# A change to a kernel

A Trainium2 kernel in Tile for eight cores. Each change is traced through the code before it is run; then its result is given, and at the end why.

## The reference

~~~python
import numpy as np
import jax
import jax.numpy as jnp
def _softmax(x, axis=-1):
    return jax.nn.softmax(x, axis=axis)
def _gelu(x):
    return jax.nn.gelu(x, approximate=True)
def _silu(x):
    return jax.nn.silu(x)
def _sigmoid(x):
    return jax.nn.sigmoid(x)
def _layernorm(x, axis=-1, eps=1e-05):
    m = jnp.mean(x, axis=axis, keepdims=True)
    v = jnp.var(x, axis=axis, keepdims=True)
    return (x - m) / jnp.sqrt(v + eps)
def _scatter_add(tgt, idx, src, axis=0):
    return tgt.at[idx].add(src)
def _segment_sum(src, seg, n):
    return jax.ops.segment_sum(src, seg, n)
kernel_name = 'mk_rec_standalone_d1_rec_r8_8570af'
def setup_float32(seed: int=0):
    np.random.seed(seed)
    _w = jnp.asarray
    def _rec_inputs():
        import jax
        import jax.numpy as jnp
        _rk = jax.random.key(0)
        r_x = -0.000611745 + 1.00059 * jax.random.normal(jax.random.fold_in(_rk, 1), (512, 39, 32), jnp.float32)
        return r_x
    r_x = _rec_inputs()
    def _L0_rec_setup():
        import jax, jax.numpy as jnp
        import numpy as np
        LAYER_SIZE = [200, 200, 200]
        SPLIT_HALF = True
        key = jax.random.key(0)
        ks = jax.random.split(key, 8)
        B, F0, D = (256, 39, 32)
        field_nums = [F0]
        for i, s in enumerate(LAYER_SIZE):
            field_nums.append(s // 2 if SPLIT_HALF and i != len(LAYER_SIZE) - 1 else s)
        inp = {'x': jax.random.normal(ks[0], (B, F0, D), dtype=jnp.float32)}
        for i, s in enumerate(LAYER_SIZE):
            fan_in = field_nums[i] * F0
            scale = float(np.sqrt(6.0 / (fan_in + s)))
            inp[f'W{i}'] = jax.random.uniform(ks[1 + i], (fan_in, s), dtype=jnp.float32, minval=-scale, maxval=scale)
            inp[f'b{i}'] = jnp.zeros((s,), dtype=jnp.float32)
        return inp
    _L0_rec_all = _L0_rec_setup()
    _L0_rec_in = {k: v for k, v in _L0_rec_all.items() if k in ('W0', 'W1', 'W2', 'b0', 'b1', 'b2')}
    del _L0_rec_all
    return {'r_x': r_x, 'L0_rec_W0': _L0_rec_in['W0'], 'L0_rec_W1': _L0_rec_in['W1'], 'L0_rec_W2': _L0_rec_in['W2'], 'L0_rec_b0': _L0_rec_in['b0'], 'L0_rec_b1': _L0_rec_in['b1'], 'L0_rec_b2': _L0_rec_in['b2']}
def reference_float32(r_x, L0_rec_W0, L0_rec_W1, L0_rec_W2, L0_rec_b0, L0_rec_b1, L0_rec_b2):
    import jax
    import jax.numpy as jnp
    def _L0_rec_ref(x, W0, W1, W2, b0, b1, b2):
        import jax, jax.numpy as jnp
        import numpy as np
        LAYER_SIZE = [200, 200, 200]
        SPLIT_HALF = True
        Ws = [W0, W1, W2]
        bs = [b0, b1, b2]
        B, F0, D = x.shape
        hidden = x
        finals = []
        n_layers = len(LAYER_SIZE)
        for i in range(n_layers):
            z = jnp.einsum('bmd,bnd->bmnd', x, hidden).reshape(B, -1, D)
            cur = jnp.einsum('bcd,co->bod', z, Ws[i]) + bs[i][None, :, None]
            cur = jax.nn.relu(cur)
            if SPLIT_HALF and i != n_layers - 1:
                half = LAYER_SIZE[i] // 2
                hidden, direct = (cur[:, :half, :], cur[:, half:, :])
            else:
                direct = cur
                hidden = cur
            finals.append(direct)
        result = jnp.concatenate(finals, axis=1)
        return jnp.sum(result, axis=-1)
    y = _L0_rec_ref(r_x, L0_rec_W0, L0_rec_W1, L0_rec_W2, L0_rec_b0, L0_rec_b1, L0_rec_b2)
    return y
_drawn_inputs = setup_float32
def setup_float32(seed=0):
    import zlib
    import numpy as np
    out = dict(_drawn_inputs(seed))
    spreads = {'L0_rec_b0': (0.0, 0.1), 'L0_rec_b1': (0.0, 0.1), 'L0_rec_b2': (0.0, 0.1)}
    factors = {}
    for name, (base, spread) in spreads.items():
        noise = np.random.default_rng([zlib.crc32(name.encode()), seed]).standard_normal(out[name].shape)
        drawn = base * np.exp(spread * noise) if base else spread * noise
        out[name] = jnp.asarray(drawn.astype(out[name].dtype))
    for name, factor in factors.items():
        out[name] = (out[name] * factor).astype(out[name].dtype)
    return out
def setup_inputs():
    return {k: jnp.asarray(v).astype(jnp.bfloat16) for k, v in setup_float32(0).items()}
def reference(**inputs):
    out = reference_float32(**{k: v.astype(jnp.float32) for k, v in inputs.items()})
    return jax.tree.map(lambda v: v.astype(jnp.bfloat16), out)
~~~

## The kernel

This version passes the check below.

~~~python
from contextlib import ExitStack
import concourse.bass as bass
from concourse import mybir
from concourse.masks import make_identity
BF = mybir.dt.bfloat16
F32 = mybir.dt.float32
MUL = mybir.AluOpType.mult
RELU = mybir.ActivationFunctionType.Relu
NB = 64
T = 512
NG = 4
F = 39
SUB = T // 128
def input_shard_spec():
    return {"r_x": (("core_a", "core_b", "hbm"), None, None)}
def kernel(tc, ins, outs):
    nc = tc.nc
    x, out = ins["r_x"], outs[0]
    W = [ins["L0_rec_W0"], ins["L0_rec_W1"], ins["L0_rec_W2"]]
    B = [ins["L0_rec_b0"], ins["L0_rec_b1"], ins["L0_rec_b2"]]
    xd = nc.dram_tensor("xd", [40, NB * 32], BF)
    hd = [[nc.dram_tensor(f"hd{l}_{g}", [100, T], BF) for g in range(NG)] for l in range(2)]
    with ExitStack() as es:
        con = es.enter_context(tc.tile_pool(name="con", bufs=1))
        zp = es.enter_context(tc.tile_pool(name="zp", bufs=6))
        wk = es.enter_context(tc.tile_pool(name="wk", bufs=4))
        pa = es.enter_context(tc.tile_pool(name="pa", bufs=4, space=bass.MemoryType.PSUM))
        pt = es.enter_context(tc.tile_pool(name="pt", bufs=2, space=bass.MemoryType.PSUM))
        po = es.enter_context(tc.tile_pool(name="po", bufs=1, space=bass.MemoryType.PSUM))
        ident = con.tile([128, 128], BF, name="ident")
        ones4 = con.tile([128, 124], BF, name="ones4")
        XB = con.tile([128, NB * 32], BF, name="XB")
        XA = con.tile([128, 13, NB * 32], BF, name="XA")
        X = con.tile([128, 8, NB * 32], BF, name="X")
        W0 = con.tile([128, 13, 200], BF, name="W0")
        WL = [con.tile([128, 8, 4, 200], BF, name=f"WL{l}") for l in range(2)]
        H = [con.tile([128, 4, T], BF, name=f"H{i}") for i in range(3)]
        osum = po.tile([64, 400], F32, name="osum")
        make_identity(nc, ident[:])
        nc.gpsimd.memset(ones4[:], 0.0)
        for c in range(4):
            nc.gpsimd.memset(ones4[32 * c:32 * c + 32, 60 + c:61 + c], 1.0)
        nc.gpsimd.memset(XB[96:128, :], 1.0)
        nc.gpsimd.memset(XA[96:128, 0, :], 1.0)
        nc.gpsimd.memset(X[96:128, 7, :], 1.0)
        for i in range(3):
            nc.gpsimd.memset(H[i][96:128, :, :], 1.0)
        for l in range(2):
            nc.gpsimd.memset(WL[l][96:128, 7, :, :], 0.0)
        nc.sync.dma_start(xd[0:F, :].rearrange("m (b d) -> m b d", d=32), x.rearrange("b m d -> m b d"))
        def load_XA(t0, t1):
            for mm in range(3):
                nc.sync.dma_start(XB[F * mm:F * mm + F, t0:t1], xd[0:F, t0:t1])
            for mm in range(3):
                nc.sync.dma_start(
                    XA[F * mm:F * mm + F, :, t0:t1],
                    xd[mm:F:3, t0:t1].rearrange("c (o t) -> o c t", o=1).to_broadcast([F, 13, t1 - t0]))
        def load_X(t0, t1):
            for r in range(5):
                nj = 8 if r < 4 else 7
                nc.sync.dma_start(
                    X[25 * r:25 * r + 25, 0:nj, t0:t1],
                    xd[r:F:5, t0:t1].rearrange("c (o t) -> o c t", o=1).to_broadcast([25, nj, t1 - t0]))
        def load_W(l, j0, j1):
            w = W[l + 1]
            for j in range(j0, j1):
                nr = 5 if j < 7 else 4
                nc.scalar.dma_start(
                    WL[l][0:25 * nr, j, :, :],
                    w[500 * j:500 * j + 100 * nr, :].rearrange("(p i) o -> p i o", i=4))
            if j1 == 8:
                nc.scalar.dma_start(WL[l][125:126, 7, 3, :], B[l + 1].rearrange("(a o) -> a o", a=1))
        nc.scalar.dma_start(W0[0:117, :, :], W[0].rearrange("(k p) o -> p k o", p=117))
        nc.scalar.dma_start(W0[117:118, 0, :], B[0].rearrange("(a o) -> a o", a=1))
        load_XA(0, T)
        load_XA(T, 2 * T)
        load_X(0, T)
        load_W(0, 0, 8)
        load_XA(2 * T, 4 * T)
        load_X(T, 4 * T)
        load_W(1, 0, 8)
        first = [True]
        def accs():
            return [pa.tile([128, 2, 200], F32, name="acc", tag="acc") for _ in range(SUB // 2)]
        def mm4(acc, ztile, K, wap, k, nk):
            for s in range(SUB):
                nc.tensor.matmul(
                    acc[s // 2][:, s % 2, :], ztile[0:K, s * 128:(s + 1) * 128], wap,
                    start=(k == 0 and s % 2 == 0), stop=(k == nk - 1), skip_group_check=True)
        def finish(l, g, acc, last):
            rr = []
            for a in range(SUB // 2):
                r = wk.tile([128, 2, 200], BF, name="r", tag="r")
                nc.scalar.activation(r[:], acc[a][:], RELU)
                rr.append(r)
            if l < 2:
                tp = pt.tile([128, T], BF, name="tp", tag="tp")
                for s in range(SUB):
                    nc.tensor.transpose(tp[0:100, s * 128:(s + 1) * 128], rr[s // 2][:, s % 2, 0:100], ident[:])
                ht = wk.tile([128, T], BF, name="ht", tag="ht")
                nc.scalar.activation(ht[0:100, :], tp[0:100, :], mybir.ActivationFunctionType.Copy)
                nc.sync.dma_start(hd[l][g][:, :], ht[0:100, :])
            lo, w = (100, 100) if l < 2 else (0, 200)
            for s in range(SUB):
                gs = g * SUB + s
                nc.tensor.matmul(
                    osum[:, 100 * l:100 * l + w], ones4[:, 60 - 4 * gs:124 - 4 * gs],
                    rr[s // 2][:, s % 2, lo:200], start=first[0], stop=(last and s == SUB - 1),
                    skip_group_check=True)
                first[0] = False
            if l < 2:
                Hb = H[hcnt[0] % 3]
                hcnt[0] += 1
                for r in range(5):
                    nc.sync.dma_start(Hb[25 * r:25 * r + 25, :, :], hd[l][g].rearrange("(q i) t -> q i t", i=4))
                hcur[(l, g)] = Hb
        hcnt = [0]
        hcur = {}
        def layer0(g):
            acc = accs()
            t0 = g * T
            for c in range(13):
                z = zp.tile([128, T], BF, name="z0", tag="z0")
                K = 118 if c == 0 else 117
                nc.vector.tensor_tensor(z[0:K, :], XA[0:K, c, t0:t0 + T], XB[0:K, t0:t0 + T], MUL)
                mm4(acc, z, K, W0[0:K, c, :], c, 13)
            finish(0, g, acc, False)
        def layer(l, g):
            acc = accs()
            t0 = g * T
            Hb = hcur[(l - 1, g)]
            for j in range(8):
                P = 125 if j < 7 else 126
                z = zp.tile([128, 4, T], BF, name="z", tag="z")
                nc.vector.tensor_tensor(
                    z[0:P], X[0:P, j:j + 1, t0:t0 + T].to_broadcast([P, 4, T]), Hb[0:P], MUL)
                for i in range(4):
                    K = 125 if j < 7 else (100 if i < 3 else 126)
                    mm4(acc, z[:, i, :], K, WL[l - 1][0:K, j, i, :], 4 * j + i, 32)
            finish(l, g, acc, l == 2 and g == NG - 1)
        order = [(0, 0), (0, 1), (1, 0), (0, 2), (1, 1), (2, 0), (0, 3), (1, 2), (2, 1), (1, 3), (2, 2), (2, 3)]
        for l, g in order:
            if l == 0:
                layer0(g)
            else:
                layer(l, g)
        mine = con.tile([64, 400], BF, name="mine")
        every = con.tile([64, 8, 400], BF, name="every")
        nc.vector.tensor_copy(mine[:], osum[:])
        with tc.collective(replica_groups=[list(range(8))], shared_outs=[every[:]], sems=1) as cc:
            (recv,) = cc.sems
            inc = cc.remote_dma_broadcast_einops(every[:], mine[:], remote_sem=recv, repeat="R p f -> S p R f")
            cc.wait_inc(recv, inc, acquire=[every[:]])
        nc.sync.dma_start(out.rearrange("(r p) f -> p r f", r=8), every[:])
~~~

## The check

Each version is built for the chip and then run in the instruction-level simulator with its race detector on. The run must end, and the outputs must be finite and agree with the reference within bounds. A version can fail by a data race, a semaphore race, a deadlock, NaN or inf, wrong values, a read of memory that it has not written, or a refusal by the build. The simulator fills memory that was never written with NaN and refuses most reads of bytes that still belong to an earlier tile. Tile gives a tile its slot at its first write; tiles of one tag take their slots in the order in which the code first writes them, while other ready work may be reordered; a deadlock over slots is found when the kernel is built.

## Change 1, to the kernel above

~~~diff
--- before.py
+++ after.py
@@ -1,83 +1,134 @@
 from contextlib import ExitStack
+import ml_dtypes
+import numpy as np
 import concourse.bass as bass
 from concourse import mybir
 from concourse.masks import make_identity
 BF = mybir.dt.bfloat16
 F32 = mybir.dt.float32
 MUL = mybir.AluOpType.mult
+ADD = mybir.AluOpType.add
 RELU = mybir.ActivationFunctionType.Relu
+COPY = mybir.ActivationFunctionType.Copy
 NB = 64
 T = 512
 NG = 4
 F = 39
 SUB = T // 128
+NSEL = 2
 def input_shard_spec():
     return {"r_x": (("core_a", "core_b", "hbm"), None, None)}
+def l0_tables():
+    sel = np.zeros((F, 7, 117), np.float32)
+    msk = np.zeros((117, 20), np.float32)
+    for p in range(117):
+        mm, n = divmod(p, F)
+        pi = n // 3
+        for t in range(7):
+            ina = t <= pi <= t + 6
+            c = t if ina else (7 + t if t < 6 else 7 + pi)
+            sel[3 * c + mm, t, p] = 1.0
+            v = 0.5 if c == pi else 1.0
+            if ina:
+                msk[p, t] = v
+            elif t < 6:
+                msk[p, 7 + t] = v
+            else:
+                msk[p, 13 + pi] = v
+    return sel.reshape(F, 7 * 117).astype(ml_dtypes.bfloat16), msk
 def kernel(tc, ins, outs):
     nc = tc.nc
     x, out = ins["r_x"], outs[0]
     W = [ins["L0_rec_W0"], ins["L0_rec_W1"], ins["L0_rec_W2"]]
     B = [ins["L0_rec_b0"], ins["L0_rec_b1"], ins["L0_rec_b2"]]
-    xd = nc.dram_tensor("xd", [40, NB * 32], BF)
+    NT_ = NB * 32
+    xd = nc.dram_tensor("xd", [40, NT_], BF)
     hd = [[nc.dram_tensor(f"hd{l}_{g}", [100, T], BF) for g in range(NG)] for l in range(2)]
+    sel_np, msk_np = l0_tables()
+    selc = nc.inline_tensor(sel_np, "selc")
+    mskc = nc.inline_tensor(msk_np, "mskc")
     with ExitStack() as es:
         con = es.enter_context(tc.tile_pool(name="con", bufs=1))
         zp = es.enter_context(tc.tile_pool(name="zp", bufs=6))
+        z0p = es.enter_context(tc.tile_pool(name="z0p", bufs=8))
         wk = es.enter_context(tc.tile_pool(name="wk", bufs=4))
         pa = es.enter_context(tc.tile_pool(name="pa", bufs=4, space=bass.MemoryType.PSUM))
-        pt = es.enter_context(tc.tile_pool(name="pt", bufs=2, space=bass.MemoryType.PSUM))
+        pt = es.enter_context(tc.tile_pool(name="pt", bufs=3, space=bass.MemoryType.PSUM))
         po = es.enter_context(tc.tile_pool(name="po", bufs=1, space=bass.MemoryType.PSUM))
         ident = con.tile([128, 128], BF, name="ident")
         ones4 = con.tile([128, 124], BF, name="ones4")
-        XB = con.tile([128, NB * 32], BF, name="XB")
-        XA = con.tile([128, 13, NB * 32], BF, name="XA")
-        X = con.tile([128, 8, NB * 32], BF, name="X")
-        W0 = con.tile([128, 13, 200], BF, name="W0")
+        sel = con.tile([F, 7 * 117], BF, name="sel")
+        msk = con.tile([117, 20], F32, name="msk")
+        XA = con.tile([128, NT_], BF, name="XA")
+        XA0 = con.tile([128, NSEL * T], BF, name="XA0")
+        XB = con.tile([128, 7, NT_ - NSEL * T], BF, name="XB")
+        X = con.tile([128, 8, NT_], BF, name="X")
+        WN = con.tile([117, 13, 200], BF, name="WN")
+        WT = con.tile([117, 13, 200], BF, name="WT")
+        WE = con.tile([117, 6, 200], BF, name="WE")
+        W0 = con.tile([128, 7, 200], BF, name="W0")
         WL = [con.tile([128, 8, 4, 200], BF, name=f"WL{l}") for l in range(2)]
         H = [con.tile([128, 4, T], BF, name=f"H{i}") for i in range(3)]
         osum = po.tile([64, 400], F32, name="osum")
+        tg = NSEL * T
+        nbg = tg // 32
+        for mm in range(3):
+            nc.sync.dma_start(XA0[F * mm:F * mm + F, :].rearrange("m (b d) -> m b d", d=32),
+                              x[0:nbg].rearrange("b m d -> m b d"))
+        nc.scalar.dma_start(sel[:], selc[:, :])
+        nc.scalar.dma_start(msk[:], mskc[:, :])
+        w0 = W[0].rearrange("(c p) o -> p c o", p=117)
+        w0t = W[0].rearrange("(n c m) o -> m n c o", n=F, m=3)
+        for c0, c1 in ((0, 3), (7, 10), (3, 7), (10, 13)):
+            nc.sync.dma_start(WN[:, c0:c1, :], w0[:, c0:c1, :])
+            for mm in range(3):
+                (nc.scalar if mm < 2 else nc.sync).dma_start(WT[F * mm:F * mm + F, c0:c1, :], w0t[mm, :, c0:c1, :])
+        nc.scalar.dma_start(W0[117:118, 0, :], B[0].rearrange("(a o) -> a o", a=1))
         make_identity(nc, ident[:])
         nc.gpsimd.memset(ones4[:], 0.0)
         for c in range(4):
             nc.gpsimd.memset(ones4[32 * c:32 * c + 32, 60 + c:61 + c], 1.0)
-        nc.gpsimd.memset(XB[96:128, :], 1.0)
-        nc.gpsimd.memset(XA[96:128, 0, :], 1.0)
-        nc.gpsimd.memset(X[96:128, 7, :], 1.0)
         for i in range(3):
             nc.gpsimd.memset(H[i][96:128, :, :], 1.0)
         for l in range(2):
             nc.gpsimd.memset(WL[l][96:128, 7, :, :], 0.0)
+        nc.gpsimd.memset(XA[96:128, tg:], 1.0)
+        nc.gpsimd.memset(XB[96:128, 0, :], 1.0)
+        nc.gpsimd.memset(X[96:128, 7, :], 1.0)
         nc.sync.dma_start(xd[0:F, :].rearrange("m (b d) -> m b d", d=32), x.rearrange("b m d -> m b d"))
-        def load_XA(t0, t1):
-            for mm in range(3):
-                nc.sync.dma_start(XB[F * mm:F * mm + F, t0:t1], xd[0:F, t0:t1])
-            for mm in range(3):
-                nc.sync.dma_start(
-                    XA[F * mm:F * mm + F, :, t0:t1],
-                    xd[mm:F:3, t0:t1].rearrange("c (o t) -> o c t", o=1).to_broadcast([F, 13, t1 - t0]))
+        def bc(ap, n, reps):
+            return ap.rearrange("c (o t) -> o c t", o=1).to_broadcast([n, ap.shape[0], ap.shape[1]])
         def load_X(t0, t1):
             for r in range(5):
                 nj = 8 if r < 4 else 7
-                nc.sync.dma_start(
-                    X[25 * r:25 * r + 25, 0:nj, t0:t1],
-                    xd[r:F:5, t0:t1].rearrange("c (o t) -> o c t", o=1).to_broadcast([25, nj, t1 - t0]))
+                nc.sync.dma_start(X[25 * r:25 * r + 25, 0:nj, t0:t1], bc(xd[r:F:5, t0:t1], 25, nj))
         def load_W(l, j0, j1):
             w = W[l + 1]
             for j in range(j0, j1):
                 nr = 5 if j < 7 else 4
-                nc.scalar.dma_start(
+                nc.sync.dma_start(
                     WL[l][0:25 * nr, j, :, :],
                     w[500 * j:500 * j + 100 * nr, :].rearrange("(p i) o -> p i o", i=4))
             if j1 == 8:
-                nc.scalar.dma_start(WL[l][125:126, 7, 3, :], B[l + 1].rearrange("(a o) -> a o", a=1))
-        nc.scalar.dma_start(W0[0:117, :, :], W[0].rearrange("(k p) o -> p k o", p=117))
-        nc.scalar.dma_start(W0[117:118, 0, :], B[0].rearrange("(a o) -> a o", a=1))
-        load_XA(0, T)
-        load_XA(T, 2 * T)
+                nc.sync.dma_start(WL[l][125:126, 7, 3, :], B[l + 1].rearrange("(a o) -> a o", a=1))
+        def load_XB():
+            t0 = tg
+            for mm in range(3):
+                nc.sync.dma_start(XA[F * mm:F * mm + F, t0:], xd[0:F, t0:])
+                nc.sync.dma_start(XB[F * mm:F * mm + F, 0:6, :], bc(xd[21 + mm:F:3, t0:], F, 6))
+            for mm in range(3):
+                for t in range(7):
+                    nc.sync.dma_start(
+                        XB[F * mm + 3 * t:F * mm + 3 * t + 21, t, :],
+                        xd[3 * t + mm:3 * t + mm + 1, t0:].to_broadcast([21, NT_ - t0]))
+                nc.sync.dma_start(
+                    XB[F * mm:F * mm + 18, 6, :],
+                    xd[21 + mm:F:3, t0:].rearrange("c (o t) -> c o t", o=1).to_broadcast([6, 3, NT_ - t0]))
         load_X(0, T)
         load_W(0, 0, 8)
-        load_XA(2 * T, 4 * T)
-        load_X(T, 4 * T)
+        load_XB()
+        load_X(T, 2 * T)
+        load_X(2 * T, 4 * T)
         load_W(1, 0, 8)
         first = [True]
         def accs():
@@ -87,6 +138,8 @@
                 nc.tensor.matmul(
                     acc[s // 2][:, s % 2, :], ztile[0:K, s * 128:(s + 1) * 128], wap,
                     start=(k == 0 and s % 2 == 0), stop=(k == nk - 1), skip_group_check=True)
+        hcnt = [0]
+        hcur = {}
         def finish(l, g, acc, last):
             rr = []
             for a in range(SUB // 2):
@@ -98,7 +151,7 @@
                 for s in range(SUB):
                     nc.tensor.transpose(tp[0:100, s * 128:(s + 1) * 128], rr[s // 2][:, s % 2, 0:100], ident[:])
                 ht = wk.tile([128, T], BF, name="ht", tag="ht")
-                nc.scalar.activation(ht[0:100, :], tp[0:100, :], mybir.ActivationFunctionType.Copy)
+                nc.scalar.activation(ht[0:100, :], tp[0:100, :], COPY)
                 nc.sync.dma_start(hd[l][g][:, :], ht[0:100, :])
             lo, w = (100, 100) if l < 2 else (0, 200)
             for s in range(SUB):
@@ -114,16 +167,38 @@
                 for r in range(5):
                     nc.sync.dma_start(Hb[25 * r:25 * r + 25, :, :], hd[l][g].rearrange("(q i) t -> q i t", i=4))
                 hcur[(l, g)] = Hb
-        hcnt = [0]
-        hcur = {}
-        def layer0(g):
+        def z_sel(g):
+            zs = []
+            for t in range(7):
+                ps = pt.tile([128, T], F32, name="ps", tag="tp")
+                nc.tensor.matmul(ps[0:117, :], sel[:, 117 * t:117 * t + 117], XA0[0:F, g * T:(g + 1) * T],
+                                 start=True, stop=True)
+                z = z0p.tile([128, T], BF, name="z0", tag="z0")
+                if t == 0:
+                    nc.vector.memset(z[96:128, :], 1.0)
+                nc.vector.tensor_tensor(z[0:117, :], XA0[0:117, g * T:(g + 1) * T], ps[0:117, :], MUL)
+                zs.append(z)
+            return zs
+        def fold():
+            for c0, c1 in ((0, 3), (7, 10), (3, 7), (10, 13)):
+                nc.vector.tensor_tensor(WN[:, c0:c1, :], WN[:, c0:c1, :], WT[:, c0:c1, :], ADD)
+            for t in range(7):
+                nc.scalar.activation(WE[:, t, :] if t < 6 else W0[0:117, 6, :], WN[:, t, :], COPY, scale=msk[:, t:t + 1])
+            for t in range(6):
+                nc.vector.scalar_tensor_tensor(W0[0:117, t, :], WN[:, 7 + t, :], msk[:, 7 + t:8 + t], WE[:, t, :], MUL, ADD)
+            for t in range(6):
+                nc.vector.scalar_tensor_tensor(W0[0:117, 6, :], WN[:, 7 + t, :], msk[:, 13 + t:14 + t], W0[0:117, 6, :], MUL, ADD)
+        def layer0(g, zs=None):
             acc = accs()
-            t0 = g * T
-            for c in range(13):
-                z = zp.tile([128, T], BF, name="z0", tag="z0")
+            t0 = (g - NSEL) * T
+            for c in range(7):
                 K = 118 if c == 0 else 117
-                nc.vector.tensor_tensor(z[0:K, :], XA[0:K, c, t0:t0 + T], XB[0:K, t0:t0 + T], MUL)
-                mm4(acc, z, K, W0[0:K, c, :], c, 13)
+                if zs is not None:
+                    z = zs[c]
+                else:
+                    z = z0p.tile([128, T], BF, name="z0", tag="z0")
+                    nc.vector.tensor_tensor(z[0:K, :], XB[0:K, c, t0:t0 + T], XA[0:K, g * T:(g + 1) * T], MUL)
+                mm4(acc, z, K, W0[0:K, c, :], c, 7)
             finish(0, g, acc, False)
         def layer(l, g):
             acc = accs()
@@ -138,7 +213,11 @@
                     K = 125 if j < 7 else (100 if i < 3 else 126)
                     mm4(acc, z[:, i, :], K, WL[l - 1][0:K, j, i, :], 4 * j + i, 32)
             finish(l, g, acc, l == 2 and g == NG - 1)
-        order = [(0, 0), (0, 1), (1, 0), (0, 2), (1, 1), (2, 0), (0, 3), (1, 2), (2, 1), (1, 3), (2, 2), (2, 3)]
+        zs = z_sel(0)
+        fold()
+        layer0(0, zs)
+        layer0(1, z_sel(1))
+        order = [(0, 2), (0, 3), (1, 0), (1, 1), (2, 0), (1, 2), (2, 1), (1, 3), (2, 2), (2, 3)]
         for l, g in order:
             if l == 0:
                 layer0(g)
~~~

### Trace

1. The hunks in order.
 - Imports, `NSEL = 2`, `l0_tables()`: host tables `sel` [39, 819] and `msk` [117, 20].
 - Pools: new `z0p` with 8 slots; `pt` goes from 2 to 3 banks.
 - Tiles: `sel`, `msk`, `XA0`, `WN`, `WT`, `WE` added; `XA`, `XB`, `W0` reshaped. `H` stays a list of three.
 - Loads: `XA0` comes directly from `x`, `WN` and `WT` from W0; `load_XB` replaces `load_XA`; `load_W` moves to the sync queue.
 - `hcnt` and `hcur` move above `finish`.
 - `z_sel`, `fold` and a 7-step `layer0`.
 - `order`: all four layer-0 groups now run before (1,0).

2. Is the folded algebra complete? Write a for the smaller and b for the larger block of three fields, 0 to 12. With `t <= pi <= t + 6`, c = t gives a from 0 to 6 with b − a at most 6. For t < 6 the other partitions use c = 7 + t: `pi` ≥ c covers pairs with both blocks at least 7, and `pi` ≤ c − 8 covers differences of 8 or more. At t = 6, `pi` from 0 to 5 uses c = 7 + `pi`, the difference 7. Every unordered pair occurs once. Where c equals `pi`, both ordered products are present and the weight is 0.5. The table is exact.

3. Do the folded weights match? `WN[39mm+n, c]` is the W0 row (3c+mm)·39+n. `w0t` splits rows as n·39+3c+m, so `WT` is its transpose. `fold` adds them, then takes columns 0 to 5 by `msk[:, t]` into `WE`, column 6 into `W0`, adds column 7+t by `msk[:, 7+t]`, and for t = 6 adds column 7+t by `msk[:, 13+t]`, nonzero only where `pi` equals t. The largest mask column is 18 of 20. Only one term is nonzero per partition, so the repeated bf16 adds into `W0[0:117, 6, :]` lose nothing. Values hold.

4. Are the operands legal? In `z_sel` the matmul has K = 39, M = 117, N = 512: one fp32 bank of 2048 bytes. The product reads one SBUF tensor and one PSUM tensor, and the Trainium skill's PSUM page permits one PSUM tensor input per VectorE instruction. The `fold` operands all start at partition 0, so no two SBUF inputs lie in different quadrants. A [117,1] `scale` on ScalarE is a per-partition pointer operand. PSUM banks: 4 + 3 + 1 = 8, exactly full. SBUF shrinks, since the old `XA` of 53,248 bytes becomes 4096 and `XB` takes 14,336.

5. Who writes the constant row 117 and the new tiles? In `z_sel(0)`, t = 0 does `nc.vector.memset(z[96:128, :], 1.0)` and then writes 0:117, so row 117 stays 1. For g = 2 and 3, `XA[96:128, tg:]` and `XB[96:128, 0, :]` are set to 1 and the loads stop at row 116. The bias is loaded at `W0[117:118, 0, :]`, which `fold` leaves alone. `XA` is read only from column 1024, where it is loaded; `XB` uses `t0 = (g - NSEL) * T`, 0 and 512. No unwritten byte is read.

6. Does `load_XB` place the selected rows? Columns 0 to 5 first get field 21+mm+3t on all 39 rows, then the 21 rows from 3t get field 3t+mm. For t = 6, rows 18 to 38 get field 18+mm, and rows 0 to 17 get fields 21+mm+3·`pi`, three rows each. That agrees with step 2. The last transfer has a destination of [18, 1024] and a source of [6, 3, 1024]: equal element counts, unequal shapes. Whether the builder accepts this is not shown by any printed line, and the Trainium skill does not say. It remains a small risk.

7. Can the slots deadlock? `z_sel(0)` takes 7 of 8 `z0` slots, and `layer0(0, zs)` consumes them before `z_sel(1)` needs more than one. The `ps` tiles are each freed after one multiply. Each `tp` tile is freed after its copy. No cycle closes here.

8. Who owns the `H` buffers in the new order? The lines are `Hb = H[hcnt[0] % 3]`, `hcnt[0] += 1`, `hcur[(l, g)] = Hb`. In the earlier order, (0,0) took H0, (0,1) took H1, then (1,0) read H0 and took H2, and (0,2) took H0 after that read. At most three hidden results were live.

9. The new calls: `layer0(0, zs)` takes H0; `layer0(1, z_sel(1))` takes H1; `order` begins with (0,2), which takes H2, then (0,3), where `hcnt` is 3 and 3 % 3 = 0, so it takes H0 again. The read of (0,0)'s hidden values comes only in the next entry, (1,0). Does anything preserve them? `hcur[(0, 0)]` is a reference to the tile H0, not a copy, and `layer` reads `Hb = hcur[(l - 1, g)]` from SBUF, never from `hd` again. By then H0 has been rewritten from `hd[0][3]`.

10. Would the framework rather report a race, or a read of another tile's data? `H` comes from `con`, one tile each for the whole kernel, so no tile is released or replaced. Tile tracks accesses in program order: the load of (0,3) over H0 is ordered after the load of (0,0), and the reads in (1,0) after the load of (0,3). All is synchronised, written and finite; simply the wrong group is there.

11. Follow the damage. `layer(1, 0)` multiplies X of tokens 0 to 511 by the layer-0 hidden values of tokens 1536 to 2047. Its `finish` uses `hcnt` 4, so H1, overwriting (0,1) before (1,1) reads it. So (1,1) multiplies by (1,0)'s layer-1 hidden values; its `finish` takes H2, over (0,2). Next (2,0) reads H1, still (1,0)'s own already wrong result. Then (1,2) reads H2, which holds (1,1)'s result. (1,2) takes H0, so (1,3) reads (1,2)'s result in place of (0,3)'s.

12. Can the difference be hidden by tolerance? Layers 1 and 2 fill columns 100 to 399 of `osum`. Their products pair inputs of one set of batch rows with hidden values of unrelated rows or of another layer, so the errors are of the order of the outputs. The 32-token reduction does not cancel them. The outputs stay finite because every factor is written data.

13. Weighing: the reuse of H0 at (0,3) before (1,0) reads it is certain on every schedule, since it follows from program order and three buffers. The unequal shapes in `load_XB` are only a possible refusal at build. The forecast is a run that ends with finite but wrong values.

Verdict before the run: it gives wrong values (chance of passing: 2 in 100).

### Result

The version gave wrong values.

~~~text
AssertionError: relative error 2.639929e-01 > 2e-2
assert 0.2639928765741523 < 0.02
~~~

## Trying a fix

Step 9 found it: `H[hcnt[0] % 3]` gives (0,3) the buffer H0 that (1,0) still has to read. The relative error 2.639929e-01 against 2e-2 is that wrong data. Four hidden results are live, so the list, its memset and the modulus need four buffers; this keeps the new order.

~~~diff
--- before.py
+++ after.py
@@ -69,5 +69,5 @@
         W0 = con.tile([128, 7, 200], BF, name="W0")
         WL = [con.tile([128, 8, 4, 200], BF, name=f"WL{l}") for l in range(2)]
-        H = [con.tile([128, 4, T], BF, name=f"H{i}") for i in range(3)]
+        H = [con.tile([128, 4, T], BF, name=f"H{i}") for i in range(4)]
         osum = po.tile([64, 400], F32, name="osum")
         tg = NSEL * T
@@ -89,5 +89,5 @@
         for c in range(4):
             nc.gpsimd.memset(ones4[32 * c:32 * c + 32, 60 + c:61 + c], 1.0)
-        for i in range(3):
+        for i in range(4):
             nc.gpsimd.memset(H[i][96:128, :, :], 1.0)
         for l in range(2):
@@ -163,5 +163,5 @@
                 first[0] = False
             if l < 2:
-                Hb = H[hcnt[0] % 3]
+                Hb = H[hcnt[0] % 4]
                 hcnt[0] += 1
                 for r in range(5):
~~~

Groups (0,0) to (0,3) take H0 to H3, and each (1,g) reads and then refills its own buffer, which (2,g) reads before any further write. Row 125 of H3 is also set to 1. The fourth buffer adds 4096 bytes per partition, for roughly 160 KB in all, below the usable 208 KiB. A second numeric fault in the folded weights could have been hidden, but the recount of tables and masks finds none, so a pass is expected. Chance of passing: 94 in 100.

The patched version passed the check.

The run confirms the four-buffer rotation and, for this input, the folded weights; the patched version was not run on a chip. The patch cures the fault and keeps the new order. It costs 4096 bytes per partition. The interleaving of the earlier order would also fit three buffers, but would take back the early run of layer 0.

## Why change 1 failed

`hcur[(l, g)] = Hb` stores a reference to one of the `H` tiles, so a hidden result survives only until `Hb = H[hcnt[0] % 3]` hands out the same tile again. Before the change, the order put (1,0) before (0,2), and (1,1) and (2,0) before (0,3), so each tile had its last read before it came round.

The accesses are ordered as written, so a chip would compute the same wrong values (not run).

The trace in hindsight. The forecast was right. Step 9 decided it, and steps 10 and 11 followed it correctly.

Step 12 is false for layer 2 where it says that its products pair inputs with hidden values of unrelated rows or of another layer: (2,0) to (2,3) each read the tile of their own group's layer-1 result, which is only already wrong, as step 11 says of (2,0). The verdict does not rest on it.

The runs settle step 6's doubt: the build accepted the [18, 1024] and [6, 3, 1024] transfer, also in the patched version. Step 12's size of error was a guess.

To carry over. When a change reorders producers and consumers around a hand-rotated list of buffers, count the allocations made between each write and its last read, and compare that with the number of buffers.
